# A change to a kernel

A Trainium2 kernel in Tile. Each change is traced through the code before it is run; then its result is given, and at the end why.

## The inputs

The reference program's inputs, by name, type and shape:

~~~text
x: float32 [6250, 128]
src: int32 [100000]
dst: int32 [100000]
edge_type_32: int32 [100000]
node_type_16: int32 [6250]
L0_gnn_Wk: float32 [2, 16, 128, 128]
L0_gnn_Wq: float32 [2, 16, 128, 128]
L0_gnn_Wv: float32 [2, 16, 128, 128]
L0_gnn_Wa: float32 [2, 16, 128, 128]
L0_gnn_Watt: float32 [2, 8, 32, 16, 16]
L0_gnn_Wmsg: float32 [2, 8, 32, 16, 16]
L0_gnn_pri: float32 [2, 8, 32]
L0_gnn_skip: float32 [2, 16]
L0_gnn_ln_g: float32 [2, 128]
L0_gnn_ln_b: float32 [2, 128]
L0_gnn_ff_w: float32 [128, 128]
L0_gnn_ff_b: float32 [128]
~~~

## The kernel

This version passes the check below. Parts that the changes do not touch are left out, as marked.

~~~python
import itertools
from contextlib import ExitStack
import concourse.bass as bass
import concourse.tile as tile
from concourse import mybir
from concourse.bass import ds
from concourse.masks import make_identity
from concourse._compat import with_exitstack
F32 = mybir.dt.float32
BF16 = mybir.dt.bfloat16
I32 = mybir.dt.int32
U32 = mybir.dt.uint32
AF = mybir.ActivationFunctionType
ALU = mybir.AluOpType
AX = mybir.AxisListType
PSUM = bass.MemoryType.PSUM
DRAM = bass.MemoryType.DRAM
P = 128
J = 17
BIG = 1.0e30
LN_EPS = 1e-5
SB = 4
NC = 4
BINS = P // NC
CH = 4
PIECE = 6
def bins_of_degrees(lam):
    return max(0, int(lam - 3.0 * lam ** 0.5))
# ... lines 29 to 44 stand in the diff
    tc: tile.TileContext,
    x: bass.AP,
    src: bass.AP,
    dst: bass.AP,
    etype: bass.AP,
    ntype: bass.AP,
    Wk: bass.AP,
    Wq: bass.AP,
    Wv: bass.AP,
    Wa: bass.AP,
    Watt: bass.AP,
    Wmsg: bass.AP,
    pri: bass.AP,
    skip: bass.AP,
    ln_g: bass.AP,
    ln_b: bass.AP,
    ff_w: bass.AP,
    ff_b: bass.AP,
    out: bass.AP,
):
    nc = tc.nc
    N, D = out.shape
    NP = x.shape[0]
    NT = NP // P
    EC = src.shape[1]
    NCH = EC // J
    L, TY, _, _ = Wk.shape
    _, H, RT, HS, _ = Watt.shape
    HP = H // 2
    TG = RT // 16
    TC = TY // NC
    LOW = bins_of_degrees(P * EC / N)
    CB, MB = len(OWN_SLOTS), len(MIXED_SLOTS)
    KB = list(OWN_SLOTS) * NC + list(MIXED_SLOTS)
    NB = len(KB)
    MIXED0 = NC * CB * P
    NR = NB * P
    TOP = NC * CB
# ... lines 83 to 87 left out
    assert KB[TOP] == OWN + RK * REST and RK * REST * H <= P and REST == 2
    PAD = P * EC + P
    STB0 = 4
    NEAR = 64
# ... lines 92 to 100 stand in the diff
    tabs = [dram.tile([NP * RT, 2 * D], F32, name=f"tab{l}") for l in range(L)]
    kvs = dram.tile([PAD, 1], I32, name="kvs")
    typed = dram.tile([NB, P], BF16, name="typed")
    hqx = dram.tile([NR, 3 * D], F32, name="hqx")
    hqd, xrd = hqx[:, :2 * D], hqx[:, 2 * D:]
    qrd = dram.tile([NR, D], F32, name="qrd")
    ident = keep.tile([P, P], F32, name="ident")
    make_identity(nc, ident)
# ... lines 109 to 117 left out
    row2 = keep.tile([P, TG, NB], I32, name="row2")
    alpha = keep.tile([P, L, NB], F32, name="alpha")
    beta = keep.tile([P, L, NB], F32, name="beta")
    over = keep.tile([1, 1], I32, name="over")
    deepest = keep.tile([1, 1], I32, name="deepest")
    tyr = keep.tile([NB, P], BF16, name="tyr")
# ... lines 124 to 131 stand in the diff
    gt = wts.tile([P, L, D], F32, name="gt")
    bt = wts.tile([P, L, D], F32, name="bt")
    ffw = wts.tile([P, D], F32, name="ffw")
    ffb = wts.tile([1, D], F32, name="ffb")
    one_row = wts.tile([1, P], F32, name="one_row")
# ... lines 137 to 151 stand in the diff
        first = nc.vector.tensor_scalar(prit, prit, 1.0 / float(HS) ** 0.5, None, op0=ALU.mult)
        nc.vector.tensor_tensor(bdk, bdk, prit.unsqueeze(2).to_broadcast([P, RT, 2 * HS]),
# ... lines 154 to 164 stand in the diff
        nc.sync.dma_start(ffw, ff_w)
        nc.sync.dma_start(ffb, ff_b.unsqueeze(0))
        nc.vector.memset(one_row, 1.0)
    def superblocks(n):
# ... lines 169 to 171 left out
    def superblocks_of_slots(many):
        def cuts(n, k):
# ... lines 174 to 177 left out
            for first in range(1, min(SB, n) + 1):
                for rest in cuts(n - first, k - 1):
                    yield (first, *rest)
# ... lines 181 to 185 left out
    def behind(what, other):
        tc.add_manual_dep(
# ... lines 188 to 190 left out
            reason="not wanted sooner")
    stream = {}
    class Held:
        def __init__(self, engine):
            self.engine = engine
        def __getattr__(self, name):
            issue = getattr(self.engine, name)
            def held(*args, **kwargs):
                put = issue(*args, **kwargs)
# ... lines 200 to 208 left out
    on = On()
    def rows(ap, i0, k):
# ... lines 211 to 218 left out
        for _ in linear_steps(pool, types, ntb, hT, n, outs):
            pass
    def linear_steps(pool, types, ntb, hT, n, outs):
        types = list(types)
        some = 2 if len(types) > TC else TC
        for t0 in range(0, len(types), some):
# ... lines 225 to 230 left out
            if t != types[-1]:
                yield
    def linear_of(pool, nps, types, ntb, hT, n, w):
        types = list(types)
        some, ps = 2 if len(types) > TC else TC, None
        for t0 in range(0, len(types), some):
            xms = list(masked(pool, types[t0:t0 + some], ntb, hT, n))
            yield
            if ps is None:
                ps = nps.tile([P, SB * P], F32, name="nb")
            for t, xm in xms:
                on.tensor.matmul(ps[:, :n], w[:, t, :], xm[:, :n],
                                 start=(t == types[0]), stop=(t == types[-1]))
            if t != types[-1]:
                yield
        return ps
    def transposed(nps, src_of, k):
        tr = nps.tile([P, SB * P], F32, name="nb")
# ... lines 249 to 258 stand in the diff
                        "p b (t c) -> p b t c", t=16)
                    for b in range(w):
                        s = slice((hp + b) * 2 * HS, (hp + b + 1) * 2 * HS)
                        stream[nc.tensor] = nc.tensor.matmul(
                            pt[:, b], yT[s, i * P:(i + 1) * P], bd[s, tt, :],
                            start=True, stop=True)
                    c0 = half * D + hp * 2 * HS
                    to = st[:, :, c0:c0 + w * 2 * HS].rearrange("p t (b c) -> p b t c", b=w)
                    if hp in share:
# ... lines 268 to 274 stand in the diff
    pp2 = prep.enter_context(tc.tile_pool(name="prep2", bufs=2))
    pps = prep.enter_context(tc.tile_pool(name="prep_ps", bufs=1, space=PSUM))
    dsti = pp.tile([P, EC], I32, name="dsti")
    srci = pp.tile([P, EC], I32, name="srci")
    eti = pp.tile([P, EC], I32, name="eti")
    kvi = pp.tile([P, EC], I32, name="kvi")
    nxt = pp.tile([P, 1], I32, name="nxt")
# ... lines 282 to 296 stand in the diff
    nodef = pp.tile([P, NT], F32, name="nodef")
    colf = pp.tile([P, P], F32, name="colf")
    rowf = pp.tile([P, 1], F32, name="rowf")
    nc.gpsimd.iota(colf, pattern=[[1, P]], base=0, channel_multiplier=0,
                   allow_small_or_imprecise_dtypes=True)
    nc.gpsimd.iota(rowf, pattern=[[0, 1]], base=0, channel_multiplier=1,
                   allow_small_or_imprecise_dtypes=True)
    nc.gpsimd.iota(nodef, pattern=[[P, NT]], base=0, channel_multiplier=1,
# ... lines 305 to 315 stand in the diff
             for j in range(BINS)]
    for j in range(BINS):
        if j == 0 or rooms[j] != rooms[j - 1]:
            nc.gpsimd.memset(caps[:, j:], float(rooms[j]))
# ... lines 320 to 325 left out
    wide = TY * NT
    half = wide // 2
    ntrf = pp.tile([NT, P], F32, name="ntrf")
    nc.vector.tensor_copy(ntrf, ntr)
    nt_ps = pps.tile([P, NT], F32, name="ps")
    nc.tensor.transpose(nt_ps, ntrf, ident[:NT, :NT])
    above = pp.tile([P, P], F32, name="above")
    nc.vector.tensor_scalar(above, colf, rowf, None, op0=ALU.is_gt)
    above_b = pp.tile([P, P], BF16, name="above_b")
    nc.vector.tensor_copy(above_b, above)
    upto_b = pp.tile([P, P], BF16, name="upto_b")
    nc.vector.tensor_scalar(upto_b, above, -1.0, None, op0=ALU.add)
    ones_b = pp.tile([P, P], BF16, name="ones_b")
# ... lines 339 to 350 stand in the diff
    nc.vector.tensor_copy(colb, colf)
    below = pp.tile([P, P], F32, name="below")
    nc.vector.tensor_scalar(below, colf, rowf, None, op0=ALU.is_lt)
    c_pss = [tnb.tile([P, SB * P], F32, name="tb") for _ in range(2)]
    b_pss = [tnb.tile([P, SB * P], F32, name="tb") for _ in range(2)]
    for m, pss in ((ones_b, c_pss), (upto_b, b_pss)):
# ... lines 357 to 374 stand in the diff
    placeb = pp.tile([P, NT], BF16, name="placeb")
# ... lines 376 to 402 stand in the diff
        old = spans(t - 1)[1] if t else spans(t)[0]
        n = spans(t)[1] - old
        xg = tp.tile([P, XB, D], F32, name="xg", bufs=2) if n else None
        for i in range(n):
            nc.gpsimd.indirect_dma_start(
                out=xg[:, i, :], out_offset=None, in_=x,
                in_offset=bass.IndirectOffsetOnAxis(ap=inv[:, old + i:old + i + 1], axis=0))
        fetched.append(xg)
    fetch(0)
    falls = pp.tile([P, EC], F32, name="falls", tag="lo")
    nc.vector.tensor_tensor(falls[:, :EC - 1], dsti[:, :EC - 1], dsti[:, 1:], op=ALU.is_gt)
    nc.vector.tensor_tensor(falls[:, EC - 1:], dsti[:, EC - 1:], nxt, op=ALU.is_gt)
    nfalls = pp.tile([P, 2], F32, name="nfalls")
    nc.vector.tensor_reduce(nfalls[:, 0:1], falls, axis=AX.X, op=ALU.add)
    lowest = pp.tile([P, 1], F32, name="lowest")
    nc.vector.tensor_copy(lowest, dsti[:, 0:1])
    nc.vector.tensor_scalar(nfalls[:, 1:2], dsti[:, EC - 1:], lowest, None, op0=ALU.subtract)
    nc.vector.tensor_scalar(nfalls[:, 1:2], nfalls[:, 1:2], float(NEAR), None, op0=ALU.is_ge)
    nc.vector.tensor_tensor(nfalls[:, 0:1], nfalls[:, 0:1], nfalls[:, 1:2], op=ALU.max)
    nf_ps = pps.tile([P, 1], F32, name="ps")
    nc.tensor.matmul(nf_ps, ones, nfalls[:, 0:1], start=True, stop=True)
    nc.vector.scalar_tensor_tensor(kvi, srci, float(RT), eti, op0=ALU.mult, op1=ALU.add)
    nfi = pp.tile([1, 1], I32, name="nfi")
# ... lines 426 to 440 stand in the diff
        nc.sync.dma_start(sk, skip[l:l + 1, :].to_broadcast([P, TY]))
        nc.scalar.activation(sk, sk, AF.Sigmoid)
        sks.append(sk)
    prep_order.close()
    shift_t = pp.tile([P, TY], I32, name="shift_t")
    odd = pp.tile([P, 1], F32, name="odd")
    is_row = pp.tile([P, 2], F32, name="is_row")
    def settled():
        nc.vector.tensor_tensor(first_t[:, 0], first_t[:, 0], base_t[:, 0], op=ALU.subtract)
        nc.vector.tensor_scalar(first_t[:, 1], first_t[:, 0], 0.0, None, op0=ALU.max)
        nc.vector.tensor_tensor(first_t[:, 1], first_t[:, 1], base_t[:, 1], op=ALU.min)
        nc.vector.tensor_copy(shift_t, first_t[:, 1])
# ... lines 453 to 458 stand in the diff
                                    op1=ALU.mult)
    def ordered(got, deg):
        tot_ps = pps.tile([P, NT], F32, name="ps")
        nc.tensor.matmul(tot_ps, ones, deg, start=True, stop=True)
# ... lines 463 to 465 left out
        pre_ps = pps.tile([P, NT], F32, name="ps")
        nc.tensor.matmul(pre_ps, above, deg, start=True, stop=True)
        ptr = pp.tile([P, NT], F32, name="ptr")
        yield
        nc.vector.tensor_tensor_scan(ptr, ones[:, :NT], tot, 0.0, op0=ALU.mult, op1=ALU.add)
        nc.vector.tensor_tensor(ptr, ptr, tot, op=ALU.subtract)
        nc.vector.tensor_tensor(ptr, ptr, pre_ps, op=ALU.add)
        got.append((deg, ptr))
        yield
    sorted_first = []
    def degrees_any(got):
        loi = pp.tile([P, EC], I32, name="loi", tag="lo")
        hii = pp.tile([P, EC], I32, name="hii", tag="srci")
        lob = pp.tile([P, EC], BF16, name="lob", tag="eti")
        hib = pp.tile([P, EC], BF16, name="hib", tag="onehot")
        nc.vector.tensor_single_scalar(loi, dsti, P - 1, op=ALU.bitwise_and)
        nc.vector.tensor_single_scalar(hii, dsti, 7, op=ALU.arith_shift_right)
        nc.vector.tensor_copy(lob, loi)
        nc.vector.tensor_copy(hib, hii)
        deg_ps = pps.tile([P, NT], F32, name="ps")
        for c in range(NCH):
            cols = slice(c * J, (c + 1) * J)
            ol = tp.tile([P, J, P], BF16, name="ol", tag="st", bufs=STB0)
            oh = tp.tile([P, J, NT], BF16, name="oh", tag="st", bufs=STB0)
            nc.vector.tensor_tensor(ol, lob[:, cols].unsqueeze(2).to_broadcast([P, J, P]),
                                    colb.unsqueeze(1).to_broadcast([P, J, P]), op=ALU.is_equal)
            nc.vector.tensor_tensor(oh, hib[:, cols].unsqueeze(2).to_broadcast([P, J, NT]),
                                    colb[:, :NT].unsqueeze(1).to_broadcast([P, J, NT]),
                                    op=ALU.is_equal)
            for j in range(J):
                sorted_first.append(
                    nc.tensor.matmul(deg_ps, ol[:, j, :], oh[:, j, :], start=(c == 0 and j == 0),
                                     stop=(c == NCH - 1 and j == J - 1)))
        nc.vector.tensor_copy(deg_far, deg_ps)
        yield from ordered(got, deg_far)
    def degrees(got):
        rel = pp.tile([P, EC + NEAR], F32, name="rel", tag="lo")
        nc.vector.tensor_scalar(rel[:, :EC], dsti, lowest, None, op0=ALU.subtract)
        nc.vector.tensor_scalar(rel[:, EC:], colf[:, :NEAR], -1.0, float(NEAR - 1),
                                op0=ALU.mult, op1=ALU.add)
        nid = pp.tile([P, NEAR], I32, name="nid")
        nc.vector.tensor_scalar(nid, rel[:, EC:], lowest, None, op0=ALU.add)
        parts = pp.tile([P, 2, NEAR], I32, name="nidparts")
        nc.vector.tensor_single_scalar(parts[:, 0], nid, P - 1, op=ALU.bitwise_and)
        nc.vector.tensor_single_scalar(parts[:, 1], nid, 7, op=ALU.arith_shift_right)
        sums = pp.tile([P, EC], F32, name="sums", tag="eti")
        near, ends = sums[:, :NEAR], sums[:, NEAR:2 * NEAR + 1]
        at = sums[:, 3 * NEAR:5 * NEAR].rearrange("p (a c) -> p a c", a=2)
# ... lines 514 to 516 left out
        for c0 in range(0, NEAR, 8):
# ... lines 518 to 529 left out
        deg_ps = pps.tile([P, NT], F32, name="ps")
        counted = []
        def counts(c0):
            sl = slice(c0, c0 + SB)
            ol = pp2.tile([P, SB, P], BF16, name="ol", tag="oc")
# ... lines 535 to 537 left out
            oh = pp2.tile([P, SB, NT], BF16, name="oh", tag="rh", bufs=1)
# ... lines 539 to 547 left out
        def summed():
            c0, ol, ov = counted.pop(0)
# ... lines 550 to 553 left out
        for c0 in range(0, NEAR, SB):
# ... lines 555 to 568 left out
    with tc.If(unsorted > 0):
        found = []
        for _ in degrees_any(found):
# ... lines 572 to 576 left out
        with tc.For_i(0, EC, 1) as j:
# ... lines 578 to 582 left out
            c0 = pp.tile([P, 1], I32, name="c0")
            nc.gpsimd.indirect_dma_start(
                out=c0, out_offset=None, in_=cnt[:],
                in_offset=bass.IndirectOffsetOnAxis(ap=pair[:, 0:1], axis=0))
            dr_ps = pps.tile([P, P], F32, name="ps")
            nc.tensor.transpose(dr_ps, df.to_broadcast([P, P]), ident)
            same = pp.tile([P, P], F32, name="same")
# ... lines 590 to 595 left out
            nc.vector.tensor_reduce(n_prior, prior, axis=AX.X, op=ALU.add)
            c0f = pp.tile([P, 1], F32, name="c0f")
            nc.vector.tensor_copy(c0f, c0)
# ... lines 599 to 603 left out
            nc.vector.tensor_scalar(last, n_prior, 1.0, n_same, op0=ALU.add, op1=ALU.is_equal)
            spare = pp.tile([P, 1], F32, name="spare")
            nc.vector.tensor_scalar(spare, rowf, float(NP), None, op0=ALU.add)
# ... lines 607 to 609 left out
            nc.vector.tensor_tensor(to, df, spare, op=ALU.add)
            nc.gpsimd.indirect_dma_start(
                out=cnt[:], out_offset=bass.IndirectOffsetOnAxis(ap=to[:, 0:1], axis=0),
                in_=c1, in_offset=None)
            nc.gpsimd.indirect_dma_start(
                out=order[:], out_offset=bass.IndirectOffsetOnAxis(ap=pos[:, 0:1], axis=0),
                in_=pair, in_offset=None)
        both = tp.tile([P, EC, 2], I32, name="both", tag="st", bufs=STB0)
        nc.sync.dma_start(both, order.rearrange("(p j) c -> p j c", p=P))
        nc.vector.tensor_copy(dsti, both[:, :, 0])
        nc.vector.tensor_copy(kvi, both[:, :, 1])
    nc.sync.dma_start(kvs[:P * EC, 0].rearrange("(p j) -> p j", p=P), kvi)
    nc.sync.dma_start(kvs[P * EC:, :], zrow)
    for r in range(N * RT, NP * RT, P):
        n = min(P, NP * RT - r)
        nc.sync.dma_start(tabs[1][r:r + n, :], zeros[:n])
    with tc.manual_schedule(engines={mybir.EngineType.Pool, *engines}):
        def rank_order():
            found = []
            yield from degrees(found)
            deg, ptr = found[0]
            real = pp.tile([P, NT], F32, name="real")
            nc.vector.tensor_scalar(real, nodef, float(N), None, op0=ALU.is_lt)
            nc.vector.tensor_tensor(deg, deg, real, op=ALU.mult)
            clsi = pp.tile([P, NT], I32, name="clsi")
            nc.vector.tensor_single_scalar(clsi, nti, TC.bit_length() - 1,
                                           op=ALU.arith_shift_right)
# ... lines 637 to 651 left out
            row_ps = pps.tile([P, P], F32, name="ps")
# ... lines 653 to 703 left out
            rank = pp.tile([P, NT], F32, name="rank")
# ... lines 705 to 709 left out
                c_ps = pps.tile([P, SB, P], F32, name="ps")
# ... lines 711 to 755 left out
            say_ps = pps.tile([P, 4, NB], F32, name="ps")
            told = []
            def tell():
                i0, k, ol, ov = told.pop(0)
# ... lines 760 to 762 left out
            for n, (i0, k) in enumerate(superblocks(NT)):
                sl = slice(i0, i0 + k)
                pool, tags = (pp, ("eti", "lo")) if n % 2 else (pp2, ("rl", "rv"))
                ol = pool.tile([P, SB, P], F32, name="ol", tag=tags[0], bufs=1)
# ... lines 767 to 769 left out
                oh = pp2.tile([P, SB, NB], F32, name="rh", bufs=1)
# ... lines 771 to 796 left out
            some = pp.tile([P, NB], I32, name="some")
            nc.vector.tensor_scalar(some, meta[:, 0], -1.0, float(NP - 1),
                                    op0=ALU.add, op1=ALU.min)
            ty_ps = pps.tile([NB, P], F32, name="ps")
# ... lines 801 to 806 left out
            beside = limits_of(meta, full, rest_at)
            stored = []
            for i0, k in superblocks(NB):
                for b in range(i0, i0 + k):
                    nc.gpsimd.indirect_dma_start(
                        out=ell[:, KO[b]:KO[b] + (OWN if b == TOP else KB[b])], out_offset=None,
                        in_=kvs[:],
                        in_offset=bass.IndirectOffsetOnAxis(ap=start[:, b:b + 1], axis=0))
# ... lines 815 to 822 left out
                for i in range(k):
                    nc.gpsimd.indirect_dma_start(
                        out=xr[:, i, :], out_offset=None, in_=x,
                        in_offset=bass.IndirectOffsetOnAxis(ap=some[:, i0 + i:i0 + i + 1], axis=0))
# ... lines 827 to 830 left out
                if i0 <= TOP < i0 + k:
                    for _ in beside:
                        pass
                    nc.gpsimd.indirect_dma_start(
                        out=ell[:, KO[TOP] + OWN:KO[TOP] + OWN + REST], out_offset=None, in_=kvs[:],
                        in_offset=bass.IndirectOffsetOnAxis(ap=rest_at[0][:, 0:1], axis=0))
            nc.sync.dma_start(*stored.pop())
            yield "done"
        def limits_of(meta, full, rest_at):
# ... lines 840 to 847 left out
            row_ps = pps.tile([P, 2], F32, name="ps")
# ... lines 849 to 865 left out
            of_ps = pps.tile([P, P + 2], F32, name="ps")
# ... lines 867 to 879 left out
            onehot = pp.tile([P, NB, TY], F32, name="onehot")
# ... lines 881 to 904 left out
            two_ps = pps.tile([2, P], F32, name="ps")
# ... lines 906 to 909 left out
            mt_ps = pps.tile([1, 2], F32, name="ps")
# ... lines 911 to 915 left out
        ranking = rank_order()
        held = {}
        def first0(got):
            n = spans(0)[1]
            assert HI[0] == 0 and HI[1] <= WIN == n * P
            xg = fetched.pop(0)
            hT, kT, vT = (tp.tile([P, w], F32, name=name)
# ... lines 923 to 925 left out
            for i0, k in ((0, 1), (1, n - 1)):
                sl = slice(i0 * P, (i0 + k) * P)
                tr = tnb.tile([P, SB * P], F32, name="tb")
                for i in range(k):
                    put = nc.tensor.transpose(tr[:, i * P:(i + 1) * P], xg[:, i0 + i, :], ident)
# ... lines 931 to 936 left out
                    ps = tnb.tile([P, SB * P], F32, name="tb")
# ... lines 938 to 944 left out
        def linears0(got, t):
            b0, b1, _ = spans(t)
            old = spans(t - 1)[1]
            n = b1 - old
            xg = fetched.pop(0)
# ... lines 950 to 953 left out
            hT, kT, vT = (tp.tile([P, w], F32, name=name)
                          for name, w in (("hT", WB * P), ("kT", WC), ("vT", WC)))
            if t + 1 < TY and HI[t + 1] - LO[t] > WIN:
                for yT in (kT, vT):
                    nc.gpsimd.memset(yT[:, WIN:HI[t + 1] - LO[t]], 0.0)
            was = spans(t - 1)[0] * P
            for to, of, end in ((hT, held[0], old * P), (kT, held[1], HI[t]),
                                (vT, held[2], HI[t])):
                nc.vector.tensor_copy(to[:, :end - LO[t]], of[:, LO[t] - was:end - was])
            yield
            for i0 in range(0, n, SB):
                k = min(SB, n - i0)
                tr = tnb.tile([P, SB * P], F32, name="tb")
                for i in range(k):
                    nc.tensor.transpose(tr[:, i * P:(i + 1) * P], xg[:, i0 + i, :], ident)
# ... lines 969 to 975 stand in the diff
                nc.tensor.matmul(ps, wkqv[:, i, t, :], hT[:, ds(at, WIN)], start=True, stop=True)
                yield
                if i:
                    nc.vector.tensor_copy(yT[:, ds(at, WIN)], ps)
                else:
                    nc.scalar.copy(yT[:, ds(at, WIN)], ps)
                yield
            held.clear()
# ... lines 984 to 1003 stand in the diff
            if not t:
                beside = itertools.chain(first, beside)
            if t + 2 < TY:
# ... lines 1007 to 1018 stand in the diff
            pass
    prep.close()
    def arm(fast):
# ... lines 1022 to 1031 left out
        nps = ctx2.enter_context(tc.tile_pool(name="nps", bufs=2 if fast else 5, space=PSUM))
        turn, held = [0], None
        if fast:
            hold_ps = ctx2.enter_context(tc.tile_pool(name="hold", bufs=1, space=PSUM))
            held = hold_ps.tile([P, 2, SB * P], F32, name="held")
# ... lines 1037 to 1062 left out
            by = npl.tile([NB, SB, P], BF16, name="by")
# ... lines 1064 to 1085 left out
        def queries0(got, i0, k, types):
# ... lines 1087 to 1092 left out
            hT = transposed(nps, lambda i: hr[:, i, :], k)
# ... lines 1094 to 1105 left out
        def edges(l):
# ... lines 1107 to 1145 left out
                ps = tps.tile([P, 2, SB * P], F32, name="tb")[:, 0, :n]
                nc.tensor.matmul(ps, by, what, start=True, stop=True)
                nc.scalar.copy(to, ps)
            def finished(s, i, chunks, kvt, a, sums, den):
                i0, k, _ = sbs[s]
                K = KB[i0 + i]
                av = a[:, :K, :]
                rest = None
                if i0 + i == TOP:
                    rest, chunks = kvt[-1], chunks[:-1]
# ... lines 1156 to 1177 left out
                on.vector.tensor_reduce(den[:, i, :], w.rearrange("p k h -> p h k"),
                                        axis=AX.X, op=ALU.add)
                acc = held[:, 0].rearrange("p (k c) -> p k c", k=CH)
                wide = acc.shape[1]
# ... lines 1182 to 1219 left out
                on.vector.tensor_reduce(sums[:, i, :], acc.rearrange("p k c -> p c k"),
                                        axis=AX.X, op=ALU.add)
# ... lines 1222 to 1253 left out
            for s, (i0, k, types) in enumerate(sbs):
# ... lines 1255 to 1260 left out
                for i in range(k):
# ... lines 1262 to 1270 left out
                    def step(end=False):
# ... lines 1272 to 1520 left out
                def store(tg, st, b=i0 + i):
                    late.append([8, (tg, st, b)])
# ... lines 1523 to 1535 left out
        def edges_any(l):
            with tc.tile_pool(name="sp", bufs=1) as sp:
# ... lines 1538 to 1548 left out
                left = sp.tile([P, NB], F32, name="left")
# ... lines 1550 to 1617 left out
                    def store(tg, st, b=i0 + i):
                        nc.sync.dma_start(
                            tabs[0].rearrange("(n g t) c -> g n (t c)", g=TG, t=16)[
                                tg, b * P:(b + 1) * P, :],
                            st.rearrange("p t c -> p (t c)"))
# ... lines 1623 to 1652 left out
def kernel(**inputs):
# ... lines 1654 to 1671 left out
    for name, a in given.items():
        arrays[f"in_{name}_dram"] = a
        args.append(nc.dram_tensor(f"in_{name}_dram", a.shape, mybir.dt.from_np(a.dtype),
                                   kind="ExternalInput").ap())
    args.append(nc.dram_tensor("out_0_dram", (n, d), F32, kind="ExternalOutput").ap())
# ... lines 1677 to 1680 left out
~~~

## The check

Each version is built for the chip and then run in the instruction-level simulator with its race detector on. The run must end, and the outputs must be finite and agree with the reference within bounds. A version can fail by a data race, a semaphore race, a deadlock, NaN or inf, wrong values, a read of memory that it has not written, or a refusal by the build. The simulator fills memory that was never written with NaN and refuses most reads of bytes that still belong to an earlier tile. Tile gives a tile its slot at its first write; tiles of one tag take their slots in the order in which the code first writes them, while other ready work may be reordered; a deadlock over slots is found when the kernel is built.

## Change 1, to the kernel above

~~~diff
--- before.py
+++ after.py
@@ -29,16 +29,20 @@
 OWN_SLOTS = (25, 21, 19, 18, 17, 16, 15, 15, 14, 12, 11)
 MIXED_SLOTS = (42, 20, 16, 14, 9)
 OWN, REST = 26, 2
+AHEAD = 4
 def windows_of_types(n, pad, types, width):
     import math
+    gone = P * (1.0 - (1.0 - 1.0 / types) ** (n // P))
     low, high = [0], [0]
     for t in range(1, types):
         share = t / types
-        mean, dev = pad + n * share, math.sqrt(n * share * (1 - share))
+        mean = pad + n * share - gone * min(t, AHEAD)
+        dev = math.sqrt(n * share * (1 - share))
         low.append(max(0, int((mean - 5.0 * dev) // P) * P))
         high.append(int(mean + 5.0 * dev) + 1)
     assert n / types + pad + 5.0 * math.sqrt(n / types) <= width
-    return low, high
+    left = n + pad - AHEAD * (gone - 5.0 * math.sqrt(P / 4.0) / 2.0)
+    return low, high, -(-int(left) // P)
 @with_exitstack
 def kernel_body(
     ctx: ExitStack,
@@ -92,9 +96,11 @@
     assert D == P and H * HS == D and H == 8 and HS == 16 and EC % J == 0 and NP > N and L == 2
     assert max(KB) * H + P <= 512 and max(KB) <= P and min(KB) >= CH and NR >= NP and NB <= P and TY == NC * TC
     WIN = SB * P
-    LO, HI = windows_of_types(N, NP - N, TY, WIN)
+    LO, HI, NS = windows_of_types(N, NP - N, TY, WIN)
+    assert NS <= NT
     WC = max(HI[t] - LO[t] for t in range(TY)) + WIN
     WB = -(-WC // P)
+    assert AHEAD <= SB and AHEAD <= TY and WC >= SB * P
     keep = ctx.enter_context(tc.tile_pool(name="keep", bufs=1))
     wts = ctx.enter_context(tc.tile_pool(name="wts", bufs=1))
     dram = ctx.enter_context(tc.tile_pool(name="dram", bufs=1, space=DRAM))
@@ -124,8 +130,8 @@
     all_rows = keep.tile([NB, P], BF16, name="all_rows")
     nc.vector.memset(all_rows, 1.0)
     wkqv = wts.tile([P, 3, TY, D], F32, name="wkqv")
-    wq0 = wts.tile([P, TY, D], F32, name="wq0")
-    wa = wts.tile([P, TY, D], F32, name="wa")
+    wqa = wts.tile([P, 2, TY, D], F32, name="wqa")
+    wq0, wa = wqa[:, 0], wqa[:, 1]
     bdk = wts.tile([P, RT, 2 * HS], F32, name="bdk")
     bdv = wts.tile([P, RT, 2 * HS], F32, name="bdv")
     prit = wts.tile([P, RT], F32, name="prit")
@@ -137,15 +143,15 @@
     def load_typed(to, w):
         nc.scalar.dma_start(to, w.rearrange("t d o -> d t o"))
     def load_edge_weights(l):
+        assert l
         nc.vector.memset(bdk, 0.0)
         nc.vector.memset(bdv, 0.0)
         for h in range(H):
             s = slice(h * HS, (h + 1) * HS)
             c = slice((h % 2) * HS, (h % 2 + 1) * HS)
             nc.scalar.dma_start(bdk[s, :, c], Watt[l, h].rearrange("t d o -> d t o"))
-            (nc.scalar if l else nc.sync).dma_start(bdv[s, :, c],
-                                                    Wmsg[l, h].rearrange("t d o -> d t o"))
-        (nc.scalar if l else nc.sync).dma_start(
+            nc.scalar.dma_start(bdv[s, :, c], Wmsg[l, h].rearrange("t d o -> d t o"))
+        nc.scalar.dma_start(
             prit,
             pri[l].unsqueeze(1).to_broadcast([H, HS, RT]))
     def scale_edge_weights():
@@ -154,11 +160,20 @@
                                 op=ALU.mult)
         return first
     engines = (mybir.EngineType.PE, mybir.EngineType.Activation, mybir.EngineType.DVE)
+    made_of = wkqv[:, 2].rearrange("p t d -> p (t d)")
     def load_first():
-        load_typed(wkqv[:, 0], Wk[0])
-        load_typed(wkqv[:, 1], Wv[0])
-        load_edge_weights(0)
+        for t0, t1 in ((0, AHEAD), (AHEAD, TY)):
+            for i, w in enumerate((Wk, Wv)):
+                nc.scalar.dma_start(wkqv[:, i, t0:t1], w[0, t0:t1].rearrange("t d o -> d t o"))
+    def load_by_type():
+        for i, w in enumerate((Watt, Wmsg)):
+            nc.sync.dma_start(
+                made_of[i * RT:(i + 1) * RT].rearrange("t (h c) -> t h c", h=H),
+                w[0].rearrange("h t d e -> t h (d e)"))
+        nc.sync.dma_start(prit, pri[0].unsqueeze(1).to_broadcast([H, HS, RT]))
     def load_later():
+        nc.sync.dma_start(wq0, Wq[0].rearrange("t d o -> d t o"))
+        nc.sync.dma_start(wa, Wa[0].rearrange("t d o -> d t o"))
         for l in range(L):
             nc.sync.dma_start(gt[:, l], ln_g[l:l + 1, :].to_broadcast([P, D]))
             nc.sync.dma_start(bt[:, l], ln_b[l:l + 1, :].to_broadcast([P, D]))
@@ -249,10 +264,10 @@
         for i in range(k):
             on.tensor.transpose(tr[:, i * P:(i + 1) * P], src_of(i), ident)
         return tr
-    def table_block(pool, ps_pool, kT, vT, i, share, bufs, store, w=1):
+    def table_block(pool, ps_pool, kT, vT, i, share, bufs, store, w=1, take=None, fine=False):
         for tg in range(TG):
             tt = slice(tg * 16, (tg + 1) * 16)
-            st = pool.tile([P, 16, 2 * D], F32, name="st", bufs=bufs)
+            st = take() if take else pool.tile([P, 16, 2 * D], F32, name="st", bufs=bufs)
             for half, (yT, bd) in enumerate(((kT, bdk), (vT, bdv))):
                 for hp in range(0, HP, w):
                     pt = ps_pool.tile([P, w, SB * P], F32, name="tb").rearrange(
@@ -268,7 +283,10 @@
                         nc.vector.tensor_copy(to, pt)
                     else:
                         stream[nc.scalar] = nc.scalar.copy(to, pt)
-                yield
+                    if fine:
+                        yield
+                if not fine:
+                    yield
             store(tg, st)
     prep = ctx.enter_context(ExitStack())
     pp = prep.enter_context(tc.tile_pool(name="prep", bufs=1))
@@ -282,15 +300,14 @@
     nti = pp.tile([P, NT], I32, name="nti")
     ntr = pp.tile([NT, P], I32, name="ntr")
     nc.sync.dma_start(ntr, ntype.rearrange("(i p) -> i p", p=P))
+    load_by_type()
     nc.sync.dma_start(dsti, dst[0:P])
     nc.sync.dma_start(nxt, dst[1:P + 1, 0:1])
     nc.sync.dma_start(srci, src)
     nc.sync.dma_start(eti, etype)
-    nc.sync.dma_start(wq0, Wq[0].rearrange("t d o -> d t o"))
-    nc.sync.dma_start(wa, Wa[0].rearrange("t d o -> d t o"))
     prep_order = ctx.enter_context(ExitStack())
     prep_order.enter_context(tc.manual_schedule(
-        engines={mybir.EngineType.DVE, mybir.EngineType.Pool}))
+        engines={mybir.EngineType.Pool, *engines}))
     load_first()
     coli = pp.tile([P, P], I32, name="coli")
     rowi = pp.tile([P, 1], I32, name="rowi")
@@ -305,11 +322,17 @@
                    allow_small_or_imprecise_dtypes=True)
     nc.gpsimd.iota(coli, pattern=[[1, P]], base=0, channel_multiplier=0)
     nc.gpsimd.iota(rowi, pattern=[[0, 1]], base=0, channel_multiplier=1)
+    toend = pp.tile([P, NT], F32, name="toend", tag="rank")
+    nc.gpsimd.iota(toend, pattern=[[-1, NT]], base=NT, channel_multiplier=0,
+                   allow_small_or_imprecise_dtypes=True)
+    rowend = pp.tile([P, 1], F32, name="rowend")
+    nc.gpsimd.iota(rowend, pattern=[[0, 1]], base=NT * P, channel_multiplier=1,
+                   allow_small_or_imprecise_dtypes=True)
     tp = prep.enter_context(tc.tile_pool(name="tp", bufs=2))
     tnb = prep.enter_context(tc.tile_pool(name="tnb", bufs=7, space=PSUM))
     base_t = pp.tile([P, 2, TY], F32, name="base_t")
     for t in range(TY):
-        nc.gpsimd.memset(base_t[:, 0, t:t + 1], float(LO[t]))
+        nc.gpsimd.memset(base_t[:, 0, t:t + 1], float(LO[t] + 1))
         nc.gpsimd.memset(base_t[:, 1, t:t + 1], float(HI[t] - LO[t]))
     caps = pp.tile([P, BINS], F32, name="caps")
     rooms = [P * sum(1 for k in OWN_SLOTS if j == BINS - 1 or k >= LOW + BINS - 1 - j)
@@ -339,12 +362,35 @@
     nc.vector.memset(ones_b, 1.0)
     ntf = pp.tile([P, NT], F32, name="ntf")
     nc.vector.tensor_copy(ntf, nt_ps)
-    ty1 = tp.tile([P, TY, NT], BF16, name="ty1", tag="st", bufs=STB0)
+    sort_w = tp.tile([P, 4 * P, SB * P // 32], BF16, name="sort_w", tag="st", bufs=STB0).rearrange(
+        "p a b -> p (a b)")
+    ty1 = sort_w[:, :wide].rearrange("p (t i) -> p t i", t=TY)
     nc.vector.tensor_tensor(ty1, ntf.unsqueeze(1).to_broadcast([P, TY, NT]),
                             colf[:, :TY].unsqueeze(2).to_broadcast([P, TY, NT]), op=ALU.is_equal)
-    ty1f = ty1.rearrange("p t i -> p (t i)")
-    sums_t = tp.tile([P, 4, wide], F32, name="sums_t", tag="st", bufs=STB0)
+    ty1f = sort_w[:, :wide]
+    toward = pp.tile([P, AHEAD, NT], F32, name="toward", tag="onehot")
+    nc.vector.tensor_tensor(toward, ty1[:, :AHEAD],
+                            toend.unsqueeze(1).to_broadcast([P, AHEAD, NT]), op=ALU.mult)
+    firstmost = pp.tile([P, AHEAD], F32, name="firstmost")
+    nc.vector.tensor_reduce(firstmost, toward, axis=AX.X, op=ALU.max)
+    ahead_f = pp.tile([P, AHEAD], F32, name="ahead_f")
+    nc.vector.tensor_scalar(ahead_f, firstmost, -float(P), rowend, op0=ALU.mult, op1=ALU.add)
+    ahead = pp.tile([P, AHEAD], I32, name="ahead")
+    nc.vector.tensor_scalar(ahead, ahead_f, float(NP - 1), None, op0=ALU.min)
+    xa = tp.tile([P, SB, D], F32, name="xg", bufs=2)
+    for e in range(AHEAD):
+        nc.gpsimd.indirect_dma_start(
+            out=xa[:, e, :], out_offset=None, in_=x,
+            in_offset=bass.IndirectOffsetOnAxis(ap=ahead[:, e:e + 1], axis=0))
+    nc.vector.tensor_tensor(toward, toward, firstmost.unsqueeze(2).to_broadcast([P, AHEAD, NT]),
+                            op=ALU.not_equal)
+    nc.vector.tensor_tensor(ty1[:, :AHEAD], ty1[:, :AHEAD], toward, op=ALU.mult)
+    sums_t = tp.tile([P, 4, SB * P * 2], F32, name="sums_t", tag="st", bufs=STB0)[:, :, :wide]
     cnt_t, run_t, at_t, got_t = (sums_t[:, i] for i in range(4))
+    ahead_rows = pp.tile([P, TG, AHEAD], I32, name="ahead_rows")
+    for tg in range(TG):
+        nc.vector.tensor_scalar(ahead_rows[:, tg], ahead_f, float(TG), float(tg),
+                                op0=ALU.mult, op1=ALU.add)
     ones = pp.tile([P, P], F32, name="ones")
     nc.vector.memset(ones, 1.0)
     colb = pp.tile([P, P], BF16, name="colb")
@@ -357,18 +403,94 @@
         for h, ps in enumerate(pss):
             nc.tensor.matmul(ps[:, :half], m, ty1f[:, h * half:(h + 1) * half],
                              start=True, stop=True)
+    by_e = []
+    for i in range(2):
+        ps = tnb.tile([P, SB * P], F32, name="tb")
+        for e in range(HS):
+            nc.tensor.transpose(
+                ps[:, e * RT:(e + 1) * RT],
+                made_of[i * RT:(i + 1) * RT].rearrange("t (c e) -> t c e", e=HS)[:, :, e],
+                ident[i * RT:(i + 1) * RT, i * RT:(i + 1) * RT])
+        by_e.append(ps[:, :HS * RT].rearrange("p (e t) -> p t e", e=HS))
+    pair_i = pp.tile([P, 1], I32, name="pair_i")
+    pair_of = pp.tile([P, 2], F32, name="pair_of")
+    takes = []
+    def take():
+        takes.append(takes.pop(0))
+        return takes[-1]
+    tables0 = []
+    def put0(st, rows_of_piece):
+        put = nc.gpsimd.indirect_dma_start(
+            out=tabs[0].rearrange("(n t) c -> n (t c)", t=16),
+            out_offset=bass.IndirectOffsetOnAxis(ap=rows_of_piece, axis=0),
+            in_=st.rearrange("p t c -> p (t c)"), in_offset=None,
+            bounds_check=NP * TG - 1, oob_is_err=False)
+        for other in tables0:
+            tc.declare_no_dep(put.ins, other.ins, reason="rows of other nodes")
+        tables0.append(put)
+    def ahead_linears(hT, kT, vT, e0, e1):
+        sl = slice(e0 * P, e1 * P)
+        tr = tnb.tile([P, SB * P], F32, name="tb")
+        for e in range(e0, e1):
+            nc.tensor.transpose(tr[:, (e - e0) * P:(e - e0 + 1) * P], xa[:, e, :], ident)
+        nc.scalar.copy(hT[:, sl], tr[:, :(e1 - e0) * P])
+        yield
+        for i, yT in enumerate((kT, vT)):
+            ps = tnb.tile([P, SB * P], F32, name="tb")
+            for e in range(e0, e1):
+                nc.tensor.matmul(ps[:, (e - e0) * P:(e - e0 + 1) * P], wkqv[:, i, e, :],
+                                 hT[:, e * P:(e + 1) * P], start=True, stop=True)
+            nc.scalar.copy(yT[:, sl], ps[:, :(e1 - e0) * P])
+            yield
+    def ahead_steps():
+        hT, kT, vT = (tp.tile([P, w], F32, name=name)
+                      for name, w in (("hT", WB * P), ("kT", WC), ("vT", WC)))
+        yield from ahead_linears(hT, kT, vT, 0, 1)
+        rest = ahead_linears(hT, kT, vT, 1, AHEAD)
+        for e in range(AHEAD):
+            def store(tg, st, e=e):
+                put0(st, ahead_rows[:, tg, e:e + 1])
+            for n, _ in enumerate(table_block(tp, tnb, kT, vT, e, (), STB0, store,
+                                              take=take, fine=True)):
+                if e == 0 and n >= HP:
+                    next(rest, None)
+                yield
+            for _ in rest:
+                pass
+    ahead_work = ahead_steps()
+    def beside_sort(n=1):
+        for _ in range(n):
+            next(ahead_work, None)
+    for i in range(2):
+        takes.append(tp.tile([P, 16, 2 * D], F32, name="st", bufs=STB0))
+    takes.append(wqa.rearrange("p a t d -> p (a t d)").rearrange("p (t c) -> p t c", t=16))
     nc.vector.tensor_copy(cnt_t[:, :half], c_pss[0][:, :half])
     nc.vector.tensor_copy(cnt_t[:, half:], c_pss[1][:, :half])
-    nc.vector.tensor_tensor_scan(run_t, ones[:, 0:1].to_broadcast([P, wide]), cnt_t, 0.0,
+    nc.vector.tensor_tensor_scan(run_t, ones[:, 0:1].to_broadcast([P, wide]), cnt_t, 1.0,
                                  op0=ALU.mult, op1=ALU.add)
     for h in range(2):
         nc.vector.tensor_tensor(at_t[:, h * half:(h + 1) * half],
                                 run_t[:, h * half:(h + 1) * half], b_pss[h][:, :half], op=ALU.add)
     nc.vector.tensor_tensor(got_t, at_t, ty1f, op=ALU.mult)
+    nc.vector.tensor_single_scalar(pair_i, rowi, HS.bit_length() - 1, op=ALU.arith_shift_right)
+    nc.vector.tensor_single_scalar(pair_i, pair_i, 1, op=ALU.bitwise_and)
+    nc.vector.tensor_copy(pair_of[:, 1:2], pair_i)
+    nc.vector.tensor_scalar(pair_of[:, 0:1], pair_of[:, 1:2], -1.0, 1.0, op0=ALU.mult, op1=ALU.add)
+    nc.vector.tensor_scalar(prit, prit, 1.0 / float(HS) ** 0.5, None, op0=ALU.mult)
+    for a in range(2):
+        nc.vector.scalar_tensor_tensor(
+            bdk[:, :, a * HS:(a + 1) * HS], by_e[0], pair_of[:, a:a + 1],
+            prit.unsqueeze(2).to_broadcast([P, RT, HS]), op0=ALU.mult, op1=ALU.mult)
+    beside_sort(2)
+    for a in range(2):
+        nc.vector.tensor_scalar(bdv[:, :, a * HS:(a + 1) * HS], by_e[1], pair_of[:, a:a + 1], None,
+                                op0=ALU.mult)
+        beside_sort(2)
     place = pp.tile([P, NT], F32, name="place")
     nc.vector.tensor_reduce(place, got_t.rearrange("p (t i) -> p i t", t=TY), axis=AX.X, op=ALU.add)
+    beside_sort(2)
     placei = pp.tile([P, NT], I32, name="placei")
-    nc.vector.tensor_copy(placei, place)
+    nc.vector.tensor_scalar(placei, place, -1.0, None, op0=ALU.add)
     placep = pp.tile([P, 2, NT], I32, name="placep")
     nc.vector.tensor_single_scalar(placep[:, 1], placei, 7, op=ALU.arith_shift_right)
     nc.vector.tensor_single_scalar(placep[:, 0], placei, P - 1, op=ALU.bitwise_and)
@@ -376,27 +498,43 @@
     nc.vector.tensor_copy(placeb, placep[:, 1])
     placef = pp.tile([P, NT], F32, name="placef")
     nc.vector.tensor_copy(placef, placep[:, 0])
-    row1 = tp.tile([P, NT, P], BF16, name="row1", tag="st", bufs=STB0)
-    col1 = tp.tile([P, NT, 2, NT], BF16, name="col1", tag="st", bufs=STB0)
-    inv_ps = pps.tile([P, 2, NT], F32, name="ps")
-    for i0 in range(0, NT, 17):
-        sl = slice(i0, min(i0 + 17, NT))
+    nowhere = 2 ** (NT - 1).bit_length()
+    assert nowhere * P >= NP
+    cold = pp.tile([P, NT], BF16, name="cold")
+    nc.vector.tensor_scalar(cold, colf[:, :NT], -float(nowhere), None, op0=ALU.add)
+    inv_ps = pps.tile([P, 2, NS], F32, name="ps")
+    step, at0 = 16, wide
+    for c0, i0 in enumerate(range(0, NT, step)):
+        sl = slice(i0, min(i0 + step, NT))
         k = sl.stop - sl.start
-        nc.vector.tensor_tensor(col1[:, sl, 1], placeb[:, sl].unsqueeze(2).to_broadcast([P, k, NT]),
-                                colb[:, :NT].unsqueeze(1).to_broadcast([P, k, NT]), op=ALU.is_equal)
-        nc.vector.tensor_tensor(col1[:, sl, 0], col1[:, sl, 1],
-                                colb[:, sl].unsqueeze(2).to_broadcast([P, k, NT]), op=ALU.mult)
-        nc.vector.tensor_scalar(col1[:, sl, 1], col1[:, sl, 1], rowf, None, op0=ALU.mult)
+        at1 = at0 + (c0 % 2) * step * (P + 2 * NS)
+        at2 = at1 + step * P
+        row1 = sort_w[:, at1:at2].rearrange("p (i c) -> p i c", i=step)
+        col1 = sort_w[:, at2:at2 + step * 2 * NS].rearrange("p (i a c) -> p i a c", i=step, a=2)
+        nc.vector.tensor_tensor(col1[:, :k, 1], placeb[:, sl].unsqueeze(2).to_broadcast([P, k, NS]),
+                                colb[:, :NS].unsqueeze(1).to_broadcast([P, k, NS]), op=ALU.is_equal)
+        beside_sort(2)
+        nc.vector.tensor_tensor(col1[:, :k, 0], col1[:, :k, 1],
+                                cold[:, sl].unsqueeze(2).to_broadcast([P, k, NS]), op=ALU.mult)
+        beside_sort(2)
+        nc.vector.tensor_scalar(col1[:, :k, 1], col1[:, :k, 1], rowf, None, op0=ALU.mult)
         for i in range(sl.start, sl.stop):
-            nc.vector.tensor_scalar(row1[:, i], colb, placef[:, i:i + 1], None, op0=ALU.is_equal)
-            nc.tensor.matmul(inv_ps, row1[:, i], col1[:, i], start=(i == 0), stop=(i == NT - 1))
-    inv2 = pp.tile([P, 2, NT], F32, name="inv2")
-    nc.vector.tensor_copy(inv2, inv_ps)
-    inv = pp.tile([P, NT], I32, name="inv")
-    nc.vector.scalar_tensor_tensor(inv, inv2[:, 0], float(P), inv2[:, 1], op0=ALU.mult, op1=ALU.add)
+            nc.vector.tensor_scalar(row1[:, i - i0], colb, placef[:, i:i + 1], None,
+                                    op0=ALU.is_equal)
+            nc.tensor.matmul(inv_ps, row1[:, i - i0], col1[:, i - i0], start=(i == 0),
+                             stop=(i == NT - 1))
+            if i % 4 == 3:
+                beside_sort()
+    inv2 = pp.tile([P, NS], F32, name="inv2")
+    nc.vector.tensor_scalar(inv2, inv_ps[:, 0], float(P), float(nowhere * P),
+                            op0=ALU.mult, op1=ALU.add)
+    place2 = pp.tile([P, NS], F32, name="place2", tag="inv")
+    nc.vector.tensor_tensor(place2, inv2, inv_ps[:, 1], op=ALU.add)
+    inv = pp.tile([P, NS], I32, name="inv_get", tag="placei")
+    nc.vector.tensor_scalar(inv, place2, float(NP - 1), None, op0=ALU.min)
     def spans(t):
-        end = min(-(-(HI[t] + WIN) // P), NT)
-        return LO[t] // P, end, (LO[t + 1] if t + 1 < TY else NT * P) // P
+        end = min(-(-(HI[t] + WIN) // P), NS)
+        return LO[t] // P, end, (LO[t + 1] if t + 1 < TY else NS * P) // P
     XB = max(spans(t)[1] - (spans(t - 1)[1] if t else spans(t)[0]) for t in range(TY))
     fetched = []
     def fetch(t):
@@ -426,15 +564,21 @@
     nc.vector.tensor_copy(nfi, nf_ps[0:1, :])
     far = pp.tile([P, 1], F32, name="far")
     nc.vector.tensor_scalar(far, nf_ps, 1.0, None, op0=ALU.min)
-    rows1 = pp.tile([P, TG, NT], I32, name="rows1")
+    rows1 = pp.tile([P, TG, NS], I32, name="rows1")
     for tg in range(TG):
-        nc.vector.tensor_scalar(rows1[:, tg], inv, float(TG), float(tg), op0=ALU.mult, op1=ALU.add)
+        nc.vector.tensor_scalar(rows1[:, tg], place2, float(TG), float(tg),
+                                op0=ALU.mult, op1=ALU.add)
+    beside_sort(4)
     first_t = pp.tile([P, 2, TY], F32, name="first_t")
     odd_t = pp.tile([P, 2, TY], F32, name="odd_t")
     runs, cnts = (of.rearrange("p (t i) -> p t i", t=TY) for of in (run_t, cnt_t))
     nc.vector.tensor_tensor(first_t[:, 0], runs[:, :, 0], cnts[:, :, 0], op=ALU.subtract)
     nc.vector.tensor_tensor(odd_t[:, 1], runs[:, :, NT - 1], first_t[:, 0], op=ALU.subtract)
-    scale_edge_weights()
+    many_left = pp.tile([P, 1], F32, name="many_left")
+    nc.vector.tensor_scalar(many_left, runs[:, TY - 1, NT - 1:], float(NS * P + 1), None,
+                            op0=ALU.is_gt)
+    while len(tables0) < 4 and next(ahead_work, ahead_work) is not ahead_work:
+        pass
     sks = []
     for l in range(L):
         sk = pp2.tile([P, TY], F32, name="sk")
@@ -453,6 +597,7 @@
         nc.vector.tensor_tensor(odd_t[:, 0], first_t[:, 0], first_t[:, 1], op=ALU.not_equal)
         nc.vector.tensor_scalar(odd_t[:, 1], odd_t[:, 1], float(WIN), None, op0=ALU.is_gt)
         nc.vector.tensor_reduce(odd, odd_t.rearrange("p a t -> p (a t)"), axis=AX.X, op=ALU.max)
+        nc.vector.tensor_tensor(odd, odd, many_left, op=ALU.max)
         nc.vector.tensor_copy(nti, ntf)
         for i in range(2):
             nc.vector.tensor_scalar(is_row[:, i:i + 1], rowf, float(i), -1.0, op0=ALU.is_equal,
@@ -969,7 +1114,7 @@
                 c0 = (old - b0 + i0) * P
                 nc.scalar.copy(hT[:, c0:c0 + k * P], tr[:, :k * P])
                 yield
-            if b1 == NT and (b1 - b0) * P < HI[t] - LO[t] + WIN:
+            if b1 == NS and (b1 - b0) * P < HI[t] - LO[t] + WIN:
                 nc.vector.memset(hT[:, (b1 - b0) * P:], 0.0)
             for i, yT in enumerate((kT, vT)):
                 ps = tnb.tile([P, SB * P], F32, name="tb")
@@ -984,20 +1129,14 @@
             held.update(enumerate((hT, kT, vT)))
             got.append((kT, vT))
         load_later()
-        tables0 = []
-        def put0(st, tg, b):
-            put = nc.gpsimd.indirect_dma_start(
-                out=tabs[0].rearrange("(n t) c -> n (t c)", t=16),
-                out_offset=bass.IndirectOffsetOnAxis(ap=rows1[:, tg, b:b + 1], axis=0),
-                in_=st.rearrange("p t c -> p (t c)"), in_offset=None,
-                bounds_check=NP * TG - 1, oob_is_err=False)
-            for other in tables0:
-                tc.declare_no_dep(put.ins, other.ins, reason="rows of other nodes")
-            tables0.append(put)
         got, stage = [], ""
         fetch(1)
         first = first0(got)
-        next(first)
+        for n, _ in enumerate(ahead_work):
+            if n % HP == HP - 1:
+                stage = next(ranking, "done")
+            if n == 5 * HP:
+                next(first)
         for t in range(TY):
             b0, _, b1 = spans(t)
             beside = linears0(got, t + 1) if t + 1 < TY else iter(())
@@ -1007,12 +1146,11 @@
                 fetch(t + 2)
             for b in range(b0, b1):
                 def store(tg, st, b=b):
-                    put0(st, tg, b)
-                share = (1, 3) if b == 0 or stage in ("gathers", "done") else ()
+                    put0(st, rows1[:, tg, b:b + 1])
+                share = (1, 3) if stage in ("gathers", "done") else ()
                 for half, _ in enumerate(table_block(tp, tnb, *got[t], b - b0, share, STB0, store)):
                     next(beside, None)
-                    if b:
-                        stage = next(ranking, "done")
+                    stage = next(ranking, "done")
             for _ in beside:
                 pass
         for _ in ranking:
~~~

### Trace

**Step 1, the hunks in order.**
- `AHEAD = 4`; `windows_of_types` subtracts the early nodes and also returns `NS`.
- `LO, HI, NS` and new asserts.
- `wq0` and `wa` become the halves of one tile, `wqa`.
- `load_edge_weights` keeps only layer 1. `load_first` splits Wk and Wv by type. `load_by_type` puts Watt and Wmsg in `wkqv[:, 2]` (`made_of`). The loads of `wq0` and `wa` move into `load_later`.
- `table_block` gains `take` and `fine`.
- The prep schedule covers PE, Activation, DVE and Pool; `toend` and `rowend` are new; `base_t` gets `+ 1`.
- `ty1` moves into `sort_w` (tag `st`); `toward`, `firstmost`, `ahead` and `xa` (tag `xg`) are new; early nodes are struck out of `ty1`.
- `by_e` transposes, `takes`, `put0`, `ahead_steps`, `beside_sort`, and `bdk`/`bdv` built on DVE.
- The inverse permutation is rebuilt over `NS` columns; `rows1` uses `place2`; `many_left` joins `odd`.
- Main loop: `load_later()`, `fetch(1)`, then the rest of `ahead_work`.

**Step 2, the sizes.** The view `"p (t c) -> p t c", t=16` of `wqa` must be an `st` of 16 x 256 = 4096, so 2·TY·128 = 4096 and TY = 16. `HS * RT` floats must fit a bank of 512, and `made_of[RT:2*RT]` must start at a legal quadrant; RT = 32 fits both, so TG = 2. `NR >= NP` with NB = 4·11 + 5 = 49 gives NT at most 49. HP = 4.

**Step 3, the edge weights.** `"h t d e -> t h (d e)"` puts column h·256 + d·16 + e in row t. The view `(c e)` then has c = h·16 + d. Each transpose takes [32, 128] to [128, 32], and the identity starts on the same partition as the operand. `pair_i` is (row >> 4) & 1, the parity of h, so each half of `bdk` gets its right rows and zeros elsewhere. `prit` is scaled before its use. Each DVE instruction has one PSUM tensor input, `by_e[...]`. This part holds.

**Step 4, early nodes.** `toend` is NT − i, so `firstmost` is NT − first i. `ahead_f` is −128·firstmost + NT·128 + p = 128·i + p. With no node of the type it is NP + p: the gather clamps to NP − 1, and the scatter row is at least NP·TG, which `bounds_check` drops. Struck nodes have `got_t` 0, so place 0 and `placei` −1. Its shift is −1, which matches no column. Empty places hold `nowhere * P`, at least NP, clamped for the gather and dropped by the scatter. The scan now starts at 1.0; `LO[t] + 1` and `NS * P + 1` match it. No fault.

**Step 5, does `sort_w` hold both halves?** It has 4·128·16 = 8192 elements. For NT = 47 with a small pad, wide = 752 and NS is about 44: 752 + 2·16·(128 + 88) = 7664. It fits there. The padding of `x` is in lines not printed.

**Step 6, slots.** `st` has four: `sort_w`, `sums_t` and the two in `takes`. In the `If`, `ol`/`oh` can rotate through the first two, whose last readers come earlier in the code. `xa` is fully transposed once e = 0 ends, before `fetch(1)` needs a third `xg`. The `hT`, `kT`, `vT` of the early work are the first of two, and `first0` takes the second; the third comes in `linears0(got, 1)`, after `ahead_work` has ended. No cycle shows.

**Step 7, the third staging buffer: is `wqa` done as scratch before its weights are loaded?** Call the list A, B, W, with W = `wqa`. `takes.append(takes.pop(0)); return takes[-1]` hands out A, B, W, A, B, W, A, B for the AHEAD·TG = 8 pieces. W serves pieces 3 (e=1, tg=0) and 6 (e=2, tg=1).

**Step 8, how far the work is before `load_later()`.** The first linears yield 3 times. With `fine=True` each piece yields 2·HP = 8 times, and its store comes on the next call. For NT = 47 the `beside_sort` calls are 2 + 4 + 2 = 8 before the loop, 3 chunks · 4 = 12, then i = 3, 7, ..., 43, which is 11, then 4: 35 in all. That is 3 + 32, so piece 4 is filled and three stores are issued. The `while len(tables0) < 4` loop makes one more call: the fourth store, `take()` for piece 5 (B), and its first copy. It stops there.

With NT = 49 the sum is 8 + 16 + 12 + 4 = 40, so piece 5 is still in progress. Piece 6 would be filled only after 3 + 48 = 51 calls. A smaller NT gives fewer calls, and the `while` loop then tops up to the same point.

**Step 9, the order after that.** The main section has `load_later()` first, which issues `nc.sync.dma_start(wq0, ...)` and `nc.sync.dma_start(wa, ...)`. Next comes `for n, _ in enumerate(ahead_work)`. In that loop piece 6 calls `take()` and gets W. Its copies run over both halves (`half * D`) and all four `hp`, thus all 4096 columns of `wqa`. In code order they follow the loads, so the tracked write-after-write edge makes them wait for the DMAs and then overwrite Wq[0] and Wa[0].

Could an unprinted line drop W from `takes` or advance `ahead_work` further? Both names are new, so any line using them would be in the diff; none is. Nor does the diff load `wq0` again.

**Step 10, is it read?** `wq0` is the layer 0 query weight, and `wa` the matching output weight. The readers' lines are left out, but the kernel loads these for layer 0 only here. The queries and output map would be multiplied by K/V table rows of early nodes of type 2. Those rows are finite, and every access is ordered, so neither a race nor NaN arises from this.

**Step 11, weighing.** Steps 3 to 6 turn up no build failure or race. The overwrite in step 9 is fixed by code order on every schedule. The forecast is finite but wrong outputs.

Verdict before the run: it gives wrong values (chance of passing: 6 in 100).

### Result

The version deadlocked.

~~~text
DeadlockException: Deadlock detected!
Tile ol_667 (needed by I-657, BassTileConditionalBlock from kernel.py::714) is waiting for a slot of tag 'st' of pool 'tp' (bufs=4); only 1 of that tag's slots is held (by st_296), but this control-flow block can't start until as many are free as its body uses.
If the tiles on a line above must be live at the same time, raise bufs= for their tag or give some of them another tag.
  line 1815, in kernel: with tile.TileContext(nc) as tc:
~~~

## Trying a fix

The message names `ol_667` of the `If` as waiting on tag `st`, `bufs=4`, with `st_296` held. `st_296` is likely one of the two tiles that `takes` keeps from that tag. The eight pieces rotate over these two and `wqa`. Four stores are issued before the `If`, and the call that issues the fourth also starts piece 5; pieces 7 and 8 need the first two tiles again after the `If`. The block wants its slots free first, and at least one of those pieces comes behind it. One repair is to end every pre-`If` use of `takes` at a piece boundary and give later pieces fresh tiles. The same carried-over rotation puts piece 6 into `wqa` after `load_later()`, as step 9 found, and this place mends both. Finishing all pieces early would give up the interleaving with `ranking`.

~~~diff
--- before.py
+++ after.py
@@ -289,4 +289,6 @@
                     yield
             store(tg, st)
+            if fine:
+                yield
     prep = ctx.enter_context(ExitStack())
     pp = prep.enter_context(tc.tile_pool(name="prep", bufs=1))
@@ -417,4 +419,6 @@
     takes = []
     def take():
+        if len(tables0) >= 4:
+            return tp.tile([P, 16, 2 * D], F32, name="st", bufs=STB0)
         takes.append(takes.pop(0))
         return takes[-1]
@@ -461,5 +465,6 @@
     def beside_sort(n=1):
         for _ in range(n):
-            next(ahead_work, None)
+            if len(tables0) < 4:
+                next(ahead_work, None)
     for i in range(2):
         takes.append(tp.tile([P, 16, 2 * D], F32, name="st", bufs=STB0))
~~~

The new yield stops the work right after store 4, and the guard holds it there for any NT. Pieces 1 to 4 use the two `st` tiles, `wqa` and the first tile again, so no slot is held at the `If` and `wqa` is free before its loads. Pieces 5 to 8 rotate normally. Each piece now has nine yields, which moves `ranking` slightly forward. A second slot cycle or an unprinted reader remains the main risk; passing is more likely than not. Chance of passing: 69 in 100.

The patched version passed the check.

The pass confirms that the build orders the `If` and that the values agree; the patched version was not run on a chip. The patch cures the slot cycle. It gives up `wqa` as staging for piece 6, and the calls of piece 5 that ran before the `If`: one for NT = 47, five for NT = 49. No run tested the overwrite of `wq0` and `wa` alone, so its cure rests on the code order.

## Why change 1 failed

The deciding rule is that of the conditional, as the message puts it for tag `st`: it starts only when as many slots are free as its body uses. A staging tile whose last access must come behind the block cannot be released ahead of it. The body writes an `ol` and an `oh` of tag `st` in each of its NCH chunks, far more than four tiles, so it uses all four slots, and the one slot that the message reports as held is enough to stop it.

Before the change, the `st` tiles written ahead of the `If` (`ty1`, `sums_t`, `row1`, `col1`) had all their printed accesses ahead of it too.

On a chip. The build stops while the instructions are being ordered, so no program exists and nothing reaches a chip.

On a chip. The build stops while the instructions are being ordered, so no program exists and nothing reaches a chip.

The trace in hindsight. Step 6 went wrong: "In the `If`, `ol`/`oh` can rotate through the first two, whose last readers come earlier in the code." It treated the block as ordinary code that takes slots one at a time, and left out `both`. It listed the two tiles in `takes` but did not ask whether the block may start while they are held. Step 8 had the material for that: pieces remain after the `while len(tables0) < 4` loop, so `take()` returns the same tiles beyond the `If`. Its "No cycle shows" is false for the same reason, and so is the claim of step 11 that steps 3 to 6 turn up no build failure.

The finding of steps 7 to 10 stands in the code, though no run showed it: the loads of `wq0` and `wa` in `load_later` precede a piece that still writes `wqa`. The patched version does not have it, since `take()` stops handing out `wqa` after the fourth store. The forecast of step 11 fails, since a deadlock found in the build comes before any value.

To carry over. When a change makes a pool tile persist from before a `tc.If` to after it, count that tag's slots with the conditional taken as one unit: slots held across it by tiles that its body does not use, plus the slots its body uses, must fit in `bufs`.
